# A change to a kernel

A Trainium2 kernel in raw Bass. Each change is traced through the code before it is run; then its result is given, and at the end why.

## The inputs

From the reference program:

~~~python
kernel_name = 'mk_hybrid_d2_jaxref_r8_174a96'
~~~

The reference program's inputs, by name, type and shape:

~~~text
L0_attn_a_x: float32 [2, 1024, 128]
L0_attn_a_Wq: float32 [1024, 128]
L0_attn_a_Wk: float32 [256, 128]
L0_attn_a_Wv: float32 [256, 128]
L0_attn_a_Wo: float32 [128, 1024]
L0_attn_a_qA: float32 [8, 128]
L0_attn_a_qB: float32 [1024, 8]
L0_attn_a_kA: float32 [8, 128]
L0_attn_a_kB: float32 [256, 8]
L0_attn_a_vA: float32 [8, 128]
L0_attn_a_vB: float32 [256, 8]
L0_attn_a_oA: float32 [8, 1024]
L0_attn_a_oB: float32 [128, 8]
L0_attn_b_Wq: float32 [128, 128]
L0_attn_b_bq: float32 [128]
L0_attn_b_Wk: float32 [128, 128]
L0_attn_b_bk: float32 [128]
L0_attn_b_Wv: float32 [128, 128]
L0_attn_b_bv: float32 [128]
L0_attn_b_Wo: float32 [128, 128]
L0_attn_b_bo: float32 [128]
L0_ffn_gate_query: float32 [16, 128]
L0_ffn_log_temp: float32 []
L0_ffn_w1: float32 [16, 128, 512]
L0_ffn_b1: float32 [16, 512]
L0_ffn_w2: float32 [16, 512, 128]
L0_ffn_b2: float32 [16, 128]
L1_attn_a_Wq: float32 [128, 128]
L1_attn_a_Wk: float32 [128, 128]
L1_attn_a_Wv: float32 [128, 128]
L1_attn_a_Wo: float32 [128, 128]
L1_attn_b_time_decay: float32 [128]
L1_attn_b_time_first: float32 [128]
L1_attn_b_time_mix_k: float32 [1, 1, 128]
L1_attn_b_time_mix_v: float32 [1, 1, 128]
L1_attn_b_time_mix_r: float32 [1, 1, 128]
L1_attn_b_W_key: float32 [128, 128]
L1_attn_b_W_value: float32 [128, 128]
L1_attn_b_W_receptance: float32 [128, 128]
L1_attn_b_W_output: float32 [128, 128]
L1_ffn_ln1_w: float32 [128]
L1_ffn_c_attn_w: float32 [128, 384]
L1_ffn_c_proj_w: float32 [128, 128]
L1_ffn_ln2_w: float32 [128]
L1_ffn_router_w: float32 [128, 8]
L1_ffn_w1: float32 [128, 2048]
L1_ffn_w2: float32 [2048, 128]
~~~

## The kernel

This version passes the check below. Parts that the changes do not touch are left out, as marked.

~~~python
from contextlib import ExitStack, contextmanager
import concourse.bass as bass
from concourse import mybir
import numpy as np
F32 = mybir.dt.float32
U32 = mybir.dt.uint32
BF16 = mybir.dt.bfloat16
F32R = mybir.dt.float32r
ALU = mybir.AluOpType
ACT = mybir.ActivationFunctionType
AX = mybir.AxisListType.X
P = 128
B, T = 2, 1024
NT = T // P
TT = B * NT
N = B * T
HALF = 512
MASKED = -1.0e30
NQ, NKV, HD, RANK = 16, 4, 64, 8
REP = NQ // NKV
LORA_SCALE = 16 / RANK
NH, HD8 = 16, 8
L0B_SCALE = 1.0 / np.sqrt(HD8 * 2.0) / 1.5
E0, DFF0, CAP, SINK = 16, 512, 32, 6
POOL_SLOTS = 3
LN_SERIES = 0.01
E1, F1, TOPK = 8, 256, 2
# ... lines 28 to 34 stand in the diff
        if self.names[name] > 1:
            name = f"{name}_{self.names[name]}"
        return self.ctx.enter_context(self.nc.sbuf_tensor(name, shape, dt))
@contextmanager
def phase(S, n_sems):
    sems = S.pool[:n_sems]
    with S.nc.Block() as block:
        yield block, sems
    nums = [s.num for s in sems]
    S.nc.multi_engine_barrier(list(S.nc.engines), sems_to_clear=range(min(nums), max(nums) + 1))
class Chain:
    def __init__(self, eng, sem):
        self.eng, self.sem, self.n = eng, sem, 0
# ... lines 48 to 51 left out
    def wait(self):
        self.eng.wait_ge(self.sem, self.n)
    def link(self, ins):
        self.mark(ins)
        self.wait()
def load(S, pairs):
    with phase(S, 1) as (block, (landed,)):
        @block.sync
        def _(sp):
            for dst, src in pairs:
                sp.dma_start(dst, src).then_inc(landed, 16)
            sp.wait_ge(landed, 16 * len(pairs))
def layer_norm(S, src, wcol=None):
# ... lines 65 to 90 left out
        def _(act):
            act.wait_ge(var_ready, 1)
            act.activation(S.rstd[:], S.rstd[:], ACT.Sqrt).then_inc(std_ready, 1)
            for g in range(TT // 4):
                act.wait_ge(tp_ready, g + 1)
                act.activation(S.XTf[:, g * HALF:(g + 1) * HALF], S.PS[:, g % 2, :], ACT.Copy,
                               scale=1.0 if wcol is None else wcol).then_inc(tp_read, 1)
class Unit:
    def __init__(self, chains, dst, bias=None, add_scale=None, rows=P, func=None, scale=None,
                 row_bias=None):
        self.chains, self.dst, self.bias, self.add_scale, self.rows = chains, dst, bias, add_scale, rows
        self.func, self.scale, self.row_bias = func, scale, row_bias
def products(S, units):
    on_dve = [u.add_scale is not None or u.row_bias is not None or (n % 2 == 0 and u.func is None) for n, u in enumerate(units)]
    before = [sum(on_dve[:n + 1]) for n in range(len(units))]
    def used(u):
        return max(sl.stop for sl, _ in u.chains)
    with phase(S, 3) as (block, (bank_ready, dve_read, act_read)):
# ... lines 109 to 121 left out
        def _(dve):
            for n, u in enumerate(units):
# ... lines 124 to 126 left out
                bank = S.PS[0:u.rows, n % 4, 0:used(u)]
                if u.add_scale is not None:
                    dve.scalar_tensor_tensor(u.dst, bank, u.add_scale, u.dst, ALU.mult, ALU.add).then_inc(dve_read, 1)
                elif u.row_bias is not None:
                    dve.tensor_tensor(u.dst.rearrange("p (t c) -> p t c", c=P), bank.rearrange("p (t c) -> p t c", c=P),
                                      u.row_bias.unsqueeze(1).to_broadcast([P, HALF // P, P]), ALU.add).then_inc(dve_read, 1)
                elif u.scale is not None:
                    dve.tensor_scalar(u.dst, bank, u.scale, None, ALU.mult).then_inc(dve_read, 1)
                elif u.bias is not None:
                    dve.tensor_scalar(u.dst, bank, u.bias, None, ALU.add).then_inc(dve_read, 1)
                else:
                    dve.tensor_copy(u.dst, bank).then_inc(dve_read, 1)
        @block.scalar
        def _(act):
            for n, u in enumerate(units):
# ... lines 142 to 144 left out
                bank = S.PS[0:u.rows, n % 4, 0:used(u)]
                act.activation(u.dst, bank, u.func or (ACT.Identity if u.bias is not None else ACT.Copy),
                               bias=u.bias if u.bias is not None else 0.0,
                               scale=u.scale if u.scale is not None else 1.0).then_inc(act_read, 1)
def channel_units(S, w, dst, src=None, bias=None, func=None, scale=None):
    src = S.XTf if src is None else src
    return [Unit([(slice(0, HALF), [(w, src[:, n * HALF:(n + 1) * HALF])])], dst[:, n * HALF:(n + 1) * HALF],
                 bias=bias, func=func, scale=scale) for n in range(N // HALF)]
def token_units(S, w, dst, src=None, add_scale=None, bias=None):
    src = S.XTf if src is None else src
    units = []
    for g in range(TT // 4):
        chains = [(slice(k * P, (k + 1) * P), [(src[:, (4 * g + k) * P:(4 * g + k + 1) * P], w)]) for k in range(4)]
        units.append(Unit(chains, dst[:, 4 * g:4 * g + 4, :].rearrange("p t c -> p (t c)"), add_scale=add_scale,
                          row_bias=bias))
    return units
def units_of(nk):
    out = []
    for side in range(2):
        js = range(4 * side, 4 * side + 4)
        for kt in range(nk(js[-1])):
            out.append((side, kt, P * next(n for n, j in enumerate(js) if nk(j) > kt)))
    return out
# ... lines 168 to 291 stand in the diff
            def scores(e):
# ... lines 293 to 428 stand in the diff
                        t0 = NT * b + 4 * side
# ... lines 430 to 472 stand in the diff
        def _(pe):
            for g in range(TT // 4):
                for k in range(4):
                    m = pe.transpose(S.PS[:, g, k * P:(k + 1) * P], AO[:, 4 * g + k, :], S.ident[:])
                m.then_inc(turned, 1)
        @block.vector
        def _(dve):
            for g in range(0, TT // 4, 2):
                dve.wait_ge(turned, g + 1)
                dve.tensor_copy(OT[:, g * HALF:(g + 1) * HALF], S.PS[:, g, :]).then_inc(dve_read, 1)
        @block.scalar
        def _(act):
            for g in range(1, TT // 4, 2):
                act.wait_ge(turned, g + 1)
                act.activation(OT[:, g * HALF:(g + 1) * HALF], S.PS[:, g, :], ACT.Copy).then_inc(act_read, 1)
def narrow_attention(S, Q, K, V, nk, tri, use_max):
# ... lines 489 to 504 stand in the diff
def split_b(t):
    return t.rearrange("p (b t) -> p b t", b=B)
RING = 18
def wide_heads(S, Kh, Kl, V, OT):
    PS, total = S.PS, B * REP * NT
    late = 2
    def item(s):
        ps, k = divmod(s, NT)
        return 2 * (ps // 2) + k % 2, 4 * (ps % 2) + k // 2
    with phase(S, 10) as (block, (rows_ready, max_done, exp_done, inv_done, normed, turned, act_copied, dve_copied, pv_done, o_read)):
        def scores(s):
            return PS[:, 2 * (s % 2):2 * (s % 2) + 2, :].rearrange("p a c -> p (a c)")
        @block.tensor
        def _(pe):
            for s in range(total + NT + late + 1):
                if s < total:
                    hh, j = item(s)
                    q, b = S.Qw[:, hh, j * P:(j + 1) * P], hh // REP
                    if s >= 2:
                        pe.wait_ge(exp_done, s - 1)
                    for c0 in (0, HALF):
# ... lines 526 to 529 left out
                if 0 <= t < total:
                    ps, kt = divmod(t, NT)
# ... lines 532 to 541 left out
                if 0 <= v < total:
                    ps, kt = divmod(v, NT)
# ... lines 544 to 592 left out
        def _(pool):
            for s in range(total):
                pool.wait_ge(inv_done, s + 1)
                pool.tensor_scalar(S.Pr[:, s % RING, :], S.Pr[:, s % RING, :], S.rinv4[:, s % 4:s % 4 + 1], None,
                                   ALU.mult).then_inc(normed, 1)
def attention_l0a(S, D):
    with ExitStack() as ctx:
        outer, S.ctx = S.ctx, ctx
        V = S.sb("l0a_v", [P, B, NT, HD])
        Kh, Kl = S.sb("l0a_kh", [P, B, T], F32R), S.sb("l0a_kl", [P, B, T], F32R)
        S.Qw = S.sb("l0a_qw", [P, B * REP, T], F32R)
        S.nmax4, S.rsum4, S.rinv4 = (S.sb(f"l0a_{x}", [P, 4]) for x in ("nmax", "rsum", "rinv"))
# ... lines 605 to 610 left out
        with S.nc.Fori(0, NKV) as g:
# ... lines 612 to 618 left out
            with ExitStack() as S.ctx:
                t_cos, t_sin = S.sb("l0a_tc", [P, 2, HALF]), S.sb("l0a_ts", [P, 2, HALF])
                t_sum, t_hi = S.sb("l0a_sum", [P, 2, HALF]), S.sb("l0a_hi", [P, 2, HALF], F32R)
                jobs = []
                for b in range(B):
                    heads = [(slice(HD * (h % 2), HD * (h % 2 + 1)), S.Qw[0:HD, REP * b + h, :], S.Qw[HD:P, REP * b + h, :])
# ... lines 625 to 646 left out
        S.ctx = outer
def rope_project(S, x, jobs, cosT, sinT, t_cos, t_sin, t_sum, t_hi):
    units = [(job, n) for job in jobs for n in range(T // HALF)]
    with phase(S, 6) as (block, (bank_ready, bank_read, summed, hi_done, lo_done, copied)):
        @block.tensor
        def _(pe):
            for u, ((b, w, ws, scale, targets), n) in enumerate(units):
                if u >= 2:
                    pe.wait_ge(bank_read, 2 * (u - 1))
                xn = x[:, b, n * HALF:(n + 1) * HALF]
                pe.matmul(S.PS[:, 2 * (u % 2), :], w, xn, start=True, stop=True)
                pe.matmul(S.PS[:, 2 * (u % 2) + 1, :], ws, xn, start=True, stop=True).then_inc(bank_ready, 1)
# ... lines 659 to 680 left out
        def _(pool):
            for u, ((b, w, ws, scale, targets), n) in enumerate(units):
                pool.wait_ge(bank_read, 2 * (u + 1))
                if u >= 2:
                    pool.wait_ge(lo_done, u - 1)
                    pool.wait_ge(copied, u - 1)
                pool.tensor_tensor(t_sum[:, u % 2, :], t_cos[:, u % 2, :], t_sin[:, u % 2, :], ALU.add).then_inc(summed, 1)
        @block.scalar
        def _(act):
            for u, ((b, w, ws, scale, targets), n) in enumerate(units):
                act.wait_ge(summed, u + 1)
                act.activation(t_hi[:, u % 2, :], t_sum[:, u % 2, :], ACT.Copy, scale=scale).then_inc(hi_done, 1)
                for ch, hi, lo in targets:
                    ins = act.activation(hi[:, n * HALF:(n + 1) * HALF], t_sum[ch, u % 2, :], ACT.Copy, scale=scale)
                ins.then_inc(copied, 1)
def moe_l0(S, D):
    with ExitStack() as ctx:
        outer, S.ctx = S.ctx, ctx
        tA, dA = S.sb("snk_t", [P, NT, B * E0]), S.sb("snk_d", [P, NT, B * E0])
        R = B * E0
# ... lines 701 to 719 left out
        PS = S.PS
        with phase(S, 9) as (block, (lg, dve_done, to_act, from_act, tp, bc, spread, columns, landed)):
# ... lines 722 to 779 left out
            def _(dve):
# ... lines 781 to 789 left out
                def wide(x):
# ... lines 791 to 890 left out
            def _(pool):
                for s in range(NS - POOL_SLOTS, NS):
                    pool.tensor_scalar(OHT[:, s, :], S.iota[:], idxc[:, s:s + 1], gc[:, s:s + 1],
                                       ALU.is_equal, ALU.mult)
# ... lines 895 to 904 left out
        units = []
# ... lines 906 to 913 left out
        S.ctx = outer
def attention_l0b(S, D):
    with ExitStack() as ctx:
        outer, S.ctx = S.ctx, ctx
        Q, K, V = (S.sb(f"l0b_{x}", [P, N]) for x in "qkv")
        w, bias = S.w["L0_attn_b"], S.b_rows
        with ExitStack() as S.ctx:
# ... lines 921 to 924 left out
            chunks = [(QKt[:, i, NT * b:NT * (b + 1), :], (Q, K)[i][:, b * T:(b + 1) * T]) for i in range(2) for b in range(B)]
            with phase(S, 9) as (block, (squared, summed, rooted, inverse, done, divided, turned, copied, halved)):
# ... lines 927 to 938 left out
                def _(dve):
                    ch = Chain(dve, done)
                    def total(c):
# ... lines 942 to 945 left out
                    for c, (x, out) in enumerate(chunks):
# ... lines 947 to 951 left out
                        heads = x.rearrange("p t (h e) -> p t h e", e=HD8)
# ... lines 953 to 965 left out
                def _(pool):
                    pool.tensor_scalar(half_bo[:], bias[:, 3, :], 0.5, None, ALU.mult).then_inc(halved, 1)
                    pool.wait_ge(halved, 1)
                    pool.tensor_tensor(S.X[:], S.X[:], half_bo[:].unsqueeze(1).to_broadcast([P, TT, P]), ALU.add)
        S.ctx = ctx
        OT = narrow_attention(S, Q, K, V, lambda j: j + 1, "diag", False)
        products(S, token_units(S, w["o"], S.X, src=OT, add_scale=0.5))
        S.ctx = outer
def attention_l1a(S, D):
    with ExitStack() as ctx:
        outer, S.ctx = S.ctx, ctx
        Q, K, V = (S.sb(f"l1a_{x}", [P, N]) for x in "qkv")
# ... lines 978 to 982 left out
        S.ctx = outer
def block_l1(S, D):
    with ExitStack() as ctx:
        outer, S.ctx = S.ctx, ctx
# ... lines 987 to 989 left out
            def _(dve):
                dve.tensor_copy(Y[:], S.XN[:]).then_inc(copied, 1)
        layer_norm(S, Y, wcol=S.ln1[:])
# ... lines 993 to 1000 left out
        S.ctx = ctx
        layer_norm(S, Y, wcol=S.ln2[:])
# ... lines 1003 to 1005 left out
            def _(dve):
                dve.tensor_tensor(S.X[:], S.X[:], Y[:], ALU.add).then_inc(added, 1)
        S.ctx = outer
def moe_l1(S, D, Y):
# ... lines 1010 to 1015 left out
    PS = S.PS
# ... lines 1017 to 1021 left out
        def _(sp):
            load_pair(sp, 0, 0, first)
            sp.wait_ge(first, 32)
        psr = PS[:, 0, 0:TT * E1].rearrange("p (t e) -> p t e", e=E1)
        @block.tensor
        def _(pe):
            for t in range(TT):
                m = pe.matmul(psr[:, t, :], S.XTf[:, t * P:(t + 1) * P], S.w["router"], start=True, stop=True)
            m.then_inc(routed, 1)
        @block.scalar
        def _(act):
            act.wait_ge(shifted, 1)
            act.activation(ex[:], lo[:], ACT.Exp).then_inc(exped, 1)
# ... lines 1035 to 1064 left out
            def _(sp):
                load_pair(sp, 1, body * 2 + 1, landed)
                sp.wait_ge(y_ready, 8)
                load_pair(sp, 0, body * 2 + 2, following)
                sp.wait_ge(landed, 32)
                sp.wait_ge(following, 32)
# ... lines 1071 to 1112 left out
def rwkv(S, D):
    with ExitStack() as ctx:
        outer, S.ctx = S.ctx, ctx
# ... lines 1116 to 1118 left out
        K, V, R = (S.sb(f"rw_{x}", [P, N]) for x in "kvr")
# ... lines 1120 to 1135 left out
            def _(act):
                act.activation(wdec[:], S.tdecay[:], ACT.Exp).then_inc(to_act, 1)
# ... lines 1138 to 1140 left out
            def _(act):
                for i in range(3):
                    act.activation(split_b(mixes[i]), Xs[:, :, 1:T1], ACT.Copy, scale=S.tmix[:, i:i + 1]).then_inc(scaled, 1)
            @block.vector
            def _(dve):
                for i in range(3):
                    dve.wait_ge(scaled, i + 1)
                    out = split_b(mixes[i])
                    dve.scalar_tensor_tensor(out, Xs[:, :, 0:T], om[:, i:i + 1], out, ALU.mult, ALU.add)
        products(S, [unit for name, dst, src in (("k", K, mix), ("v", V, A), ("r", R, Bc))
                     for unit in channel_units(S, S.w["rwkv"][name], dst, src=src, func=ACT.Sigmoid if name == "r" else None)])
# ... lines 1152 to 1205 left out
        S.ctx = outer
SQUARES = ["l0b_q", "l0b_k", "l0b_v", "l0b_o", "l1a_q", "l1a_k", "l1a_v", "l1a_o", "c_proj",
           "rw_k", "rw_v", "rw_r", "rw_o"]
PACKED = [(n, P) for n in SQUARES + ["ident", "hidden", "hidden_t", "group", "ones"]] + [
    ("c_attn", 3 * P), ("router", E1), ("gq", E0), ("ln1", 1), ("ln2", 1), ("tmix", 3),
    ("tdecay", 1), ("tfirst", 1), ("iota", T), ("tokid", NT)]
def program(nc, D, out, layers=range(8)):
    with ExitStack() as ctx:
        S = Stage(nc, ctx)
        S.X, S.XN = S.sb("x_res", [P, TT, P]), S.sb("x_norm", [P, TT, P])
        S.XTf = S.sb("x_norm_t", [P, N])
        S.stats, S.mv, S.rstd = S.sb("ln_stats", [P, TT, 6]), S.sb("ln_mv", [P, TT, 2]), S.sb("ln_rstd", [P, TT])
        S.PS = ctx.enter_context(nc.psum_tensor("psum_banks", [P, 8, HALF], F32))
        packed, c0, at = S.sb("packed", [P, sum(w for _, w in PACKED)]), 0, {}
        for name, w in PACKED:
            at[name], c0 = packed[:, c0:c0 + w], c0 + w
        S.ident, S.group, S.ones, S.iota, S.tokid = (at[x] for x in ("ident", "group", "ones", "iota", "tokid"))
        S.ln1, S.ln2, S.tmix, S.tdecay, S.tfirst = (at[x] for x in ("ln1", "ln2", "tmix", "tdecay", "tfirst"))
        S.gq = at["gq"]
        S.ident_b, S.ones_b, S.tri_q = (S.sb(x, [P, P], BF16) for x in ("ident_b", "ones_b", "tri_q"))
        S.tri_k = S.sb("tri_k", [P, HALF], BF16)
        S.w = {"L0_attn_b": {x: at[f"l0b_{x}"] for x in "qkvo"}, "L1_attn_a": {x: at[f"l1a_{x}"] for x in "qkvo"},
               "c_attn": at["c_attn"], "c_proj": at["c_proj"], "router": at["router"],
               "rwkv": {x: at[f"rw_{x}"] for x in "kvro"}}
        S.b_rows = S.sb("b_rows", [P, 4, P])
        S.ltemp = S.sb("ltemp", [P, 1])
        S.q_parts, S.k_parts = (nc.dram_tensor(n, (B, 3, HD8, NH, T), BF16).ap() for n in ("q_parts", "k_parts"))
# ... lines 1233 to 1237 left out
            def _(dve):
                dve.memset(S.ones_b[:], 1.0)
                dve.tensor_copy(S.ident_b[:], S.ident[:])
                dve.tensor_copy(S.tri_q[:], at["hidden"])
                dve.tensor_copy(S.tri_k.rearrange("p (r q) -> p r q", q=P), at["hidden_t"].unsqueeze(1).to_broadcast([P, 4, P]))
# ... lines 1243 to 1248 left out
            def _(sp):
                sp.dma_start(out.rearrange("(t p) c -> p t c", p=P), S.X[:]).then_inc(stored, 16)
                sp.wait_ge(stored, 16)
# ... lines 1252 to 1255 left out
    half = np.concatenate([np.arange(0, HD, 2), np.arange(1, HD, 2)])
    swap = np.concatenate([half[HD // 2:], half[:HD // 2]])
    cols = []
    for g in range(NKV):
        q, k, v = [], [], []
        for pair in range(2):
# ... lines 1262 to 1264 left out
        for order in (half, swap):
# ... lines 1266 to 1316 left out
~~~

## The check

Each version is built for the chip and then run in the instruction-level simulator with its race detector on. The run must end, and the outputs must be finite and agree with the reference within bounds. A version can fail by a data race, a semaphore race, a deadlock, NaN or inf, wrong values, a read of memory that it has not written, or a refusal by the build. The simulator fills memory that was never written with NaN and refuses most reads of bytes that still belong to an earlier tile.

## Change 1, to the kernel above

~~~diff
--- before.py
+++ after.py
@@ -28,7 +28,7 @@
 class Stage:
     def __init__(self, nc, ctx):
         self.nc, self.ctx = nc, ctx
-        self.pool = [ctx.enter_context(nc.semaphore(f"stage_sem{n}")) for n in range(26)]
+        self.pool = [ctx.enter_context(nc.semaphore(f"stage_sem{n}")) for n in range(27)]
         self.names = {}
     def sb(self, name, shape, dt=F32):
         self.names[name] = self.names.get(name, 0) + 1
@@ -168,124 +168,153 @@
 PBUFS, LAG = 4, 2
 def row_jobs(nk):
     if nk(NT - 1) == 1:
-        return [("window", (i,), 0) for i in range(4)]
-    wide = [("wide", (i,), j) for j in (7, 6, 5, 4) for i in range(4)]
-    small = [("two", (a, a + 1), j) for j in (3, 2) for a in (0, 2)] + [("four", (0, 1, 2, 3), j) for j in (1, 0)]
-    out = []
-    for n, job in enumerate(wide):
-        out.append(job)
-        if n % 3 == 1 and small:
-            out.append(small.pop(0))
-    return out + small
+        return [("window", (i,), side) for side in range(2) for i in range(4)], []
+    return ([("quads", (a, a + 1), 0) for a in (0, 2)] + [("pairs", (i,), 1) for i in range(4)]
+            + [(kind, (i,), j) for kind, j in (("three", 2), ("full", 3)) for i in range(4)],
+            [(kind, (i,), j) for kind, j in (("full", 4), ("full", 5), ("three", 6), ("full", 6), ("full", 7)) for i in range(4)])
 def side_jobs(ng, nu, nk, use_max, lead):
     steps = [[] for _ in range(ng * nu + LAG + 5)]
+    def spread(events, s0, n):
+        for k, e in enumerate(events):
+            steps[s0 + k * n // len(events)].append(e)
     if use_max:
-        per, last = row_jobs(nk), max(1, nu - 3)
+        first, second = row_jobs(nk)
         for g in range(ng):
-            if g < lead:
-                steps[0] += [("rows", g, job) for job in per] + [("turn", g, 0)]
+            jobs = [("rows", g, job) for job in first + second]
+            whole = ("turn", g, (0, 1))
+            if g >= lead:
+                s0 = 1 + (g - lead) * nu
+                late = 3 if g == lead and second else 0
+                spread(jobs, s0 + late, max(1, nu - 2 - late))
+                steps[s0 + max(1, nu - 3)].append(whole)
+            elif second:
+                steps[0] += jobs[:len(first)] + [("turn", g, (0,))]
+                spread(jobs[len(first):], 1, 3)
+                steps[3].append(("turn", g, (1,)))
             else:
-                s0 = 1 + (g - lead) * nu
-                for n, job in enumerate(per):
-                    steps[s0 + n * last // len(per)].append(("rows", g, job))
-                steps[s0 + last].append(("turn", g, 0))
+                steps[0] += jobs + [whole]
     units = units_of(nk)
     for g in range(ng):
         for side in range(2):
-            steps[1 + g * nu + last_unit(units, side) + LAG + 2].append(("divide", g, side))
-    return steps
-def four_heads(S, AO, nk, tri, use_max, SLOTS):
+            steps[1 + g * nu + last_unit(units, side) + LAG + 1].append(("divide", g, side))
+    return [sorted(events, key=lambda e: e[0] != "rows") for events in steps]
+def last_unit(units, side):
+    return max(u for u, x in enumerate(units) if x[0] == side)
+def four_heads(S, Q, K, V, AO, nk, tri, use_max, SLOTS):
     units, PS, nu, ng = units_of(nk), S.PS, len(units_of(nk)), B * NH // 4
     lead = 0 if not use_max else 2 if nu < 4 else 1
     steps = side_jobs(ng, nu, nk, use_max, lead)
     order = [e for events in steps for e in events]
     number = {e: n for n, e in enumerate(order)}
-    last_rows = {g: max((n for n, e in enumerate(order) if e[0] == "rows" and e[1] == g), default=-1) for g in range(ng)}
-    hpe, base, width = (1, 4, 2 * HALF) if use_max else (2, 2, HALF)
-    K = 75 if use_max else 72
+    turns = [e for e in order if e[0] == "turn"]
+    turn_at = {e: k for k, e in enumerate(turns)}
+    last_rows = {e: max(n for n in range(number[e]) if order[n][:2] == ("rows", e[1])) for e in turns}
+    pairs, ring = (2, (4, 5, 6)) if use_max else (3, (6,))
+    rows_of_stack = 75 if use_max else 72
     keys = P * nk(NT - 1)
     n_load = 4 if keys == T else 6
     total = ng * nu
+    second_batch = {(0, 1, 2)[i] if nu < 4 else (1, 4, 7)[i]: i for i in range(3)}
+    chunks = [(split_b(x)[:, b, :], dst, b) for b in range(B) for x, dst in ((Q, S.q_parts), (K, S.k_parts))]
     def masked_units(U):
         return sum(meets(units[V % nu]) for V in range(U + 1))
     def meets(unit):
         side, kt, _ = unit
         return tri == "window" or 4 * side <= kt < 4 * side + 4
-    with phase(S, 19) as (block, sems):
+    def c_landed(e):
+        return 64 * sum(f[1] % SLOTS == e[1] % SLOTS for f in turns[:turn_at[e] + 1])
+    with phase(S, 27) as (block, sems):
         (cols_ready, exp_done, masked, pv_done, evicted, job_ready, job_read, split_done, c_split, c_copied,
-         summed) = sems[:11]
-        loaded, c_loaded = sems[11:15], sems[15:19]
-        def pair(e, w):
-            m = number[e] % 2
-            return PS.rearrange("p a c -> p (a c)")[:, m * width:m * width + w]
-        def c_psum(g):
-            return pair(("turn", g, 0), 64)[0:96, :].bitcast(BF16)
+         summed, part_done, rest_dve, rest_pool, zeroed, v_ready, ones_set) = sems[:17]
+        stored, loaded, c_loaded = sems[17:19], sems[19:23], sems[23:27]
+        def spare(e, w):
+            return PS[:, ring[number[e] % len(ring)], 0:w]
+        def c_psum(e):
+            return spare(e, 64)[0:48 * len(e[2]), :].bitcast(BF16)
         def slot(g, i):
             return 4 * (g % SLOTS) + i
+        def store_part(eng, n, i):
+            dst, b = chunks[n][1:]
+            eng.wait_ge(part_done, 6 * (n // 2) + 2 * i + n % 2 + 1)
+            eng.dma_start(dst[b, i].rearrange("d h t -> h d t"), S.parts[:, n % 2, i, :]).then_inc(stored[b], 16)
         @block.sync
         def _(sp):
             def load_group(g):
+                b, h0 = divmod(4 * g, NH)
                 if g >= SLOTS:
-                    sp.wait_ge(cols_ready, (g - SLOTS + 1) * nu * 4 // hpe)
-                b, h0 = divmod(4 * g, NH)
+                    sp.wait_ge(cols_ready, 2 * nu * (g - SLOTS + 1))
+                sp.wait_ge(stored[b], 16 * 6)
                 at = slice(slot(g, 0), slot(g, 0) + 4)
                 if keys == T:
                     sp.dma_start(S.Kst[0:72, at, :],
                                  S.k_parts[b, :, :, h0:h0 + 4, :].rearrange("j d h t -> (j d) h t").unsqueeze(0).to_broadcast([3, 24, 4, T])).then_inc(loaded[g % SLOTS], 16)
                 else:
                     for copy in range(3):
-                        sp.dma_start(S.Kst[24 * copy:24 * (copy + 1), at, 0:keys],
+                        sp.dma_start(S.Kst[24 * copy:24 * (copy + 1), at, :],
                                      S.k_parts[b, :, :, h0:h0 + 4, 0:keys].rearrange("j d h t -> (j d) h t")).then_inc(loaded[g % SLOTS], 16)
                 for part in range(3):
                     sp.dma_start(S.Qst[24 * part:24 * (part + 1), at, :],
                                  S.q_parts[b, part, :, h0:h0 + 4, :].unsqueeze(0).to_broadcast([3, HD8, 4, T])).then_inc(loaded[g % SLOTS], 16)
-            def load_c(g):
-                sp.wait_ge(c_copied, g + 1)
-                for part in range(3):
-                    sp.dma_start(S.Qst[72 + part:73 + part, slot(g, 0):slot(g, 0) + 4, :],
-                                 S.ct[32 * part:32 * (part + 1), g % 2, :]).then_inc(c_loaded[g % SLOTS], 16)
-            for g in range(min(SLOTS, ng)):
+            def load_c(e):
+                k, g, sides = turn_at[e], e[1], e[2]
+                w = 12 * len(sides)
+                sp.wait_ge(c_copied, k + 1)
+                for i in range(4):
+                    sp.dma_start(S.Qst[72:75, slot(g, i), HALF * sides[0]:HALF * (sides[-1] + 1)],
+                                 S.ct[w * i:w * (i + 1), k % 2, :]).then_inc(c_loaded[g % SLOTS], 16)
+            if use_max:
+                for row in range(72, 75):
+                    sp.dma_start(S.Kst[row:row + 1, :, :], S.ones_b[0:4 * SLOTS * keys // P, :]).then_inc(ones_set, 16)
+            for i in range(3):
+                for n in range(2):
+                    store_part(sp, n, i)
+            for g in range(SLOTS):
                 load_group(g)
+            for e in turns:
+                if e[1] < lead:
+                    load_c(e)
             for g in range(ng):
-                if use_max:
-                    if g == 0:
-                        for early in range(lead):
-                            load_c(early)
-                    if g + lead < ng:
-                        load_c(g + lead)
+                for e in turns:
+                    if e[1] == g + lead and g + lead >= lead:
+                        load_c(e)
                 if g + SLOTS < ng:
                     load_group(g + SLOTS)
         @block.tensor
         def _(pe):
             def cols(U, i):
-                (g, u), n = divmod(U, nu), (4 * U + i) // hpe
+                (g, u), n = divmod(U, nu), (4 * U + i) // 2
                 side, kt, c0 = units[u]
                 if i == 0 and u == 0:
                     pe.wait_ge(loaded[g % SLOTS], 16 * n_load * (g // SLOTS + 1))
-                    if use_max:
-                        pe.wait_ge(c_loaded[g % SLOTS], 48 * (g // SLOTS + 1))
-                if i % hpe == 0 and n >= 2:
-                    pe.wait_ge(exp_done, n - 1)
-                m = pe.matmul(PS[:, base + n % 2 * hpe + i % hpe, c0:HALF], S.Kst[0:K, slot(g, i), kt * P:(kt + 1) * P],
-                              S.Qst[0:K, slot(g, i), side * HALF + c0:(side + 1) * HALF], start=True,
+                if i == 0 and use_max and kt == 0:
+                    pe.wait_ge(c_loaded[g % SLOTS], c_landed(next(e for e in turns if e[1] == g and side in e[2])))
+                    if U == 0:
+                        pe.wait_ge(ones_set, 48)
+                if i % 2 == 0 and n >= pairs:
+                    pe.wait_ge(exp_done, n - pairs + 1)
+                bank = 2 * (n % pairs) + i % 2
+                m = pe.matmul(PS[:, bank, c0:HALF], S.Kst[0:rows_of_stack, slot(g, i), kt * P:(kt + 1) * P],
+                              S.Qst[0:rows_of_stack, slot(g, i), side * HALF + c0:(side + 1) * HALF], start=True,
                               stop=not (use_max and meets(units[u])), skip_group_check=True)
                 if use_max and meets(units[u]):
                     c1 = HALF if tri == "window" else c0 + P
-                    m = pe.matmul(PS[:, base + n % 2 * hpe + i % hpe, c0:c1], S.ident_b[:], S.tri_k[:, 0:c1 - c0], start=False,
+                    m = pe.matmul(PS[:, bank, c0:c1], S.ident_b[:], S.tri_k[:, 0:c1 - c0], start=False,
                                   stop=True, skip_group_check=True)
-                if i % hpe == hpe - 1:
+                if i % 2:
                     m.then_inc(cols_ready, 1)
             def values(U):
                 g, u = divmod(U, nu)
                 side, kt, c0 = units[u]
                 b, h0 = divmod(4 * g, NH)
-                pe.wait_ge(exp_done, 4 * (U + 1) // hpe)
+                pe.wait_ge(exp_done, 2 * (U + 1))
+                if u == 0 and h0 == 0:
+                    pe.wait_ge(v_ready, b + 1)
                 if not use_max and meets(units[u]):
                     pe.wait_ge(masked, masked_units(U))
-                if kt == 0 and g >= 1:
-                    pe.wait_ge(evicted, 2 * (g - 1) + side + 1)
+                if kt == 0 and U:
+                    pe.wait_ge(evicted, 2 * g + side)
                 for i in range(4):
-                    m = pe.matmul(PS[32 * i:32 * (i + 1), 6 + side, c0:HALF], S.Vx[:, NT * b + kt, h0 + i, :],
+                    m = pe.matmul(PS[32 * i:32 * (i + 1), 7, c0:HALF], S.Vx[:, NT * b + kt, h0 + i, :],
                                   S.Pt[:, U % PBUFS, i, c0:HALF], start=kt == 0, stop=u == last_unit(units, side),
                                   skip_group_check=True)
                 m.then_inc(pv_done, 1)
@@ -293,136 +322,187 @@
                 _, g, (kind, heads, j) = e
                 if number[e] == 0 or order[number[e] - 1][:2] != ("rows", g):
                     pe.wait_ge(loaded[g % SLOTS], 16 * n_load * (g // SLOTS + 1))
-                where = pair(e, 2 * HALF)
-                def piece(i, jq, at, w, first):
-                    return pe.matmul(where[:, at:at + w], S.Qst[0:72, slot(g, i), jq * P:(jq + 1) * P],
-                                     S.Kst[0:72, slot(g, i), 0:w], start=first, stop=False, skip_group_check=True)
-                def hide(out, n):
-                    return pe.matmul(out, S.ident_b[:], S.tri_q[:].unsqueeze(1).to_broadcast([P, n, P]), start=False, stop=True,
-                                     skip_group_check=True)
-                if kind == "wide":
-                    w = (j + 1) * P
-                    pe.matmul(where[:, 0:HALF], S.Qst[0:72, slot(g, heads[0]), j * P:(j + 1) * P],
-                              S.Kst[0:72, slot(g, heads[0]), 0:HALF], start=True, stop=True, skip_group_check=True)
-                    pe.matmul(where[:, HALF:w], S.Qst[0:72, slot(g, heads[0]), j * P:(j + 1) * P],
-                              S.Kst[0:72, slot(g, heads[0]), HALF:w], start=True, stop=False, skip_group_check=True)
-                    m = hide(where[:, w - P:w].unsqueeze(1), 1)
-                elif kind == "two":
-                    w = (j + 1) * P
+                bank = spare(e, HALF)
+                def piece(i, jq, at, k0, k1, first):
+                    return pe.matmul(bank[:, at:at + k1 - k0], S.Qst[0:72, slot(g, i), jq * P:(jq + 1) * P],
+                                     S.Kst[0:72, slot(g, i), k0:k1], start=first, stop=False, skip_group_check=True)
+                def hide(out):
+                    return pe.matmul(out, S.ident_b[:], S.tri_q[:].unsqueeze(1).to_broadcast([P, out.shape[1], P]), start=False,
+                                     stop=True, skip_group_check=True)
+                i = heads[0]
+                if kind == "full":
+                    m = piece(i, j, 0, 0, HALF, True)
+                    if j == 3:
+                        m = hide(bank[:, 3 * P:].unsqueeze(1))
+                elif kind == "three":
+                    k0 = (j - 2) * P
+                    piece(i, j, 0, k0, k0 + 3 * P, True)
+                    m = hide(bank[:, 2 * P:3 * P].unsqueeze(1))
+                elif kind == "pairs":
+                    piece(i, 1, 0, 0, 2 * P, True)
+                    piece(i, 5, 2 * P, HALF, HALF + 2 * P, False)
+                    m = hide(bank.rearrange("p (n c) -> p n c", n=2)[:, :, P:])
+                elif kind == "quads":
                     for n, i in enumerate(heads):
-                        piece(i, j, HALF * n, w, True)
-                        m = hide(where[:, HALF * n + w - P:HALF * n + w].unsqueeze(1), 1)
-                elif kind == "four":
-                    w = (j + 1) * P
-                    by = HALF // w
-                    for n0 in range(0, 4, by):
-                        for n in range(n0, n0 + min(by, 4)):
-                            piece(heads[n], j, w * n, w, n == n0)
-                        m = hide(where[:, w * n0:w * n0 + HALF].rearrange("p (n c) -> p n c", c=w)[:, :, w - P:w], by)
+                        piece(i, 0, 2 * P * n, 0, P, n == 0)
+                        piece(i, 4, 2 * P * n + P, HALF, HALF + P, False)
+                    m = hide(bank.rearrange("p (n c) -> p n c", n=4))
                 else:
-                    for side in range(2):
-                        for n in range(4):
-                            piece(heads[0], 4 * side + n, HALF * side + P * n, P, n == 0)
-                        m = hide(where[:, HALF * side:HALF * (side + 1)].rearrange("p (n c) -> p n c", c=P), 4)
+                    for n in range(4):
+                        piece(i, 4 * j + n, P * n, 0, P, n == 0)
+                    m = hide(bank.rearrange("p (n c) -> p n c", n=4))
                 return m
             def side_job(e):
                 n = number[e]
-                if n >= 2:
-                    pe.wait_ge(job_read, n - 1)
+                if n >= len(ring):
+                    pe.wait_ge(job_read, n - len(ring) + 1)
                 if e[0] == "rows":
                     m = scores(e)
                 elif e[0] == "turn":
-                    pe.wait_ge(c_split, e[1] + 1)
-                    m = pe.transpose(c_psum(e[1]), S.cs[:, e[1] % 2].rearrange("p a j -> p (a j)"), S.ident_b[:])
+                    pe.wait_ge(c_split, turn_at[e] + 1)
+                    m = pe.transpose(c_psum(e), S.cs[:, turn_at[e] % 2, 0:48 * len(e[2])], S.ident_b[:])
                 else:
                     out = 2 * e[1] + e[2]
                     pe.wait_ge(evicted, out + 1)
                     for t in range(4):
-                        m = pe.transpose(pair(e, HALF)[:, t * P:(t + 1) * P], S.Oc[:, out % 2, t * P:(t + 1) * P], S.ident[:])
+                        m = pe.transpose(spare(e, HALF)[:, t * P:(t + 1) * P], S.Oc[:, out % 2, t * P:(t + 1) * P], S.ident[:])
                 m.then_inc(job_ready, 1)
             for s, events in enumerate(steps):
                 U = s - 1
-                for i in range(4):
-                    if 0 <= U < total:
-                        cols(U, i)
-                    if i == 1 and 0 <= U - LAG < total:
-                        values(U - LAG)
-                    if i < 3 and i < len(events):
-                        side_job(events[i])
-                for e in events[3:]:
+                mid = sum(e[0] == "rows" for e in events) // 2 if U >= 0 else 0
+                if 0 <= U < total:
+                    cols(U, 0)
+                    cols(U, 1)
+                for e in events[:mid]:
                     side_job(e)
+                if 0 <= U - LAG < total:
+                    values(U - LAG)
+                if 0 <= U < total:
+                    cols(U, 2)
+                    cols(U, 3)
+                for e in events[mid:]:
+                    side_job(e)
+        def evict(eng, V):
+            (g, u), side = divmod(V, nu), units[V % nu][0]
+            if u == last_unit(units, side):
+                out = 2 * g + side
+                eng.wait_ge(pv_done, V + 1)
+                if out >= 2:
+                    eng.wait_ge(job_read, number["divide", (out - 2) // 2, out % 2] + 1)
+                if use_max:
+                    eng.activation(S.Oc[:, out % 2, :], PS[:, 7, :], ACT.Copy).then_inc(evicted, 1)
+                else:
+                    eng.tensor_copy(S.Oc[:, out % 2, :], PS[:, 7, :]).then_inc(evicted, 1)
         @block.scalar
         def _(act):
-            for s in range(len(steps)):
+            def parts(b, i):
+                for n in (2 * b, 2 * b + 1):
+                    if i:
+                        if b == 0:
+                            act.wait_ge(rest_dve, 2 * (i - 1) + n % 2 + 1)
+                        else:
+                            act.wait_ge(rest_pool, 2 * (i - 1) + n % 2 + 1)
+                    elif b:
+                        act.wait_ge(stored[0], 16 * 6)
+                    act.activation(S.parts[:, n % 2, i, :], chunks[n][0], ACT.Copy).then_inc(part_done, 1)
+            for i in range(3):
+                parts(0, i)
+            for s in range(1, total + LAG + 2):
                 U = s - 1
-                if 0 <= U < total:
-                    side, kt, c0 = units[U % nu]
-                    if U >= PBUFS:
-                        act.wait_ge(pv_done, U - PBUFS + 1)
-                    for i in range(0, 4, hpe):
-                        n = (4 * U + i) // hpe
+                if U in second_batch:
+                    parts(1, second_batch[U])
+                for half in range(2):
+                    if U < total:
+                        side, kt, c0 = units[U % nu]
+                        if U >= PBUFS and half == 0:
+                            act.wait_ge(pv_done, U - PBUFS + 1)
+                        n = 2 * U + half
                         act.wait_ge(cols_ready, n + 1)
-                        bank = base + n % 2 * hpe
-                        act.activation(S.Pt[:, U % PBUFS, i:i + hpe, c0:HALF], PS[:, bank:bank + hpe, c0:HALF], ACT.Exp).then_inc(exp_done, 1)
-                V = U - LAG - 1
-                if 0 <= V < total:
-                    (g, u), side = divmod(V, nu), units[V % nu][0]
-                    if u == last_unit(units, side):
-                        out = 2 * g + side
-                        act.wait_ge(pv_done, V + 1)
-                        if out >= 2:
-                            act.wait_ge(job_read, number["divide", (out - 2) // 2, out % 2] + 1)
-                        act.activation(S.Oc[:, out % 2, :], PS[:, 6 + side, :], ACT.Copy).then_inc(evicted, 1)
+                        bank = 2 * (n % pairs)
+                        act.activation(S.Pt[:, U % PBUFS, 2 * half:2 * half + 2, c0:HALF], PS[:, bank:bank + 2, c0:HALF], ACT.Exp).then_inc(exp_done, 1)
+                    if use_max and half == 0 and 0 <= U - LAG < total:
+                        evict(act, U - LAG)
         @block.gpsimd
         def _(pool):
-            if not use_max:
-                for U in range(total):
-                    side, kt, c0 = units[U % nu]
-                    if meets(units[U % nu]):
-                        pool.wait_ge(exp_done, 4 * (U + 1) // hpe)
-                        block_of = S.Pt[:, U % PBUFS, :, c0:c0 + P]
-                        pool.affine_select(block_of, block_of, pattern=[[0, 4], [1, P]], compare_op=ALU.is_ge, fill=0.0, base=0,
-                                           channel_multiplier=-1).then_inc(masked, 1)
+            pool.memset(S.Vx[:], 0.0).then_inc(zeroed, 1)
+            pool.wait_ge(zeroed, 1)
+            pool.memset(S.Vx[:, :, :, HD8:HD8 + 1], 1.0)
+            for b in range(B):
+                pool.tensor_copy(S.Vx[:, NT * b:NT * (b + 1), :, 0:HD8], V[:, b].rearrange("p t (h e) -> p t h e", e=HD8)).then_inc(v_ready, 1)
+            for U in range(total):
+                if U in second_batch:
+                    i = second_batch[U]
+                    for n in (2, 3):
+                        pool.wait_ge(part_done, 6 + 2 * i + n % 2 + 1)
+                        if i < 2:
+                            x = chunks[n][0]
+                            pool.tensor_tensor(x, x, S.parts[:, n % 2, i, :], ALU.subtract).then_inc(rest_pool, 1)
+                        store_part(pool, n, i)
+                side, kt, c0 = units[U % nu]
+                if not use_max and meets(units[U % nu]):
+                    pool.wait_ge(exp_done, 2 * (U + 1))
+                    block_of = S.Pt[:, U % PBUFS, :, c0:c0 + P]
+                    pool.affine_select(block_of, block_of, pattern=[[0, 4], [1, P]], compare_op=ALU.is_ge, fill=0.0, base=0,
+                                       channel_multiplier=-1).then_inc(masked, 1)
         @block.vector
         def _(dve):
             own = Chain(dve, split_done)
-            def parts(g):
-                x, out = S.nmax[:, g % 2].rearrange("p i j -> p (i j)"), S.cs[:, g % 2]
-                dve.wait_ge(job_read, last_rows[g] + 1)
-                own.link(dve.tensor_copy(out[:, 0, :], x))
-                own.link(dve.tensor_tensor(x, x, out[:, 0, :], ALU.subtract))
-                own.link(dve.tensor_copy(out[:, 1, :], x))
-                own.link(dve.tensor_tensor(x, x, out[:, 1, :], ALU.subtract))
-                dve.tensor_copy(out[:, 2, :], x).then_inc(c_split, 1)
-            for events in steps:
+            for i in range(2):
+                for n in range(2):
+                    dve.wait_ge(part_done, 2 * i + n + 1)
+                    x = chunks[n][0]
+                    dve.tensor_tensor(x, x, S.parts[:, n, i, :], ALU.subtract).then_inc(rest_dve, 1)
+            def split_shift(e):
+                k, g, sides = turn_at[e], e[1], e[2]
+                dve.wait_ge(job_read, last_rows[e] + 1)
+                if 1 in sides and nk(NT - 1) > 1:
+                    later = S.nmax[:, g % 2, :, 4:8]
+                    own.link(dve.tensor_tensor(later, later, S.nmax[:, g % 2, :, 8:12], ALU.min))
+                x = S.nmax[:, g % 2, :, 4 * sides[0]:4 * sides[-1] + 4]
+                out = S.cs[:, k % 2, 0:48 * len(sides)].rearrange("p (i a j) -> p i a j", i=4, a=3)
+                for a in range(2):
+                    own.link(dve.tensor_copy(out[:, :, a], x))
+                    own.link(dve.tensor_tensor(x, x, out[:, :, a], ALU.subtract))
+                dve.tensor_copy(out[:, :, 2], x).then_inc(c_split, 1)
+            for s, events in enumerate(steps):
+                V = s - 1 - LAG
+                if not use_max and 0 <= V < total:
+                    evict(dve, V)
                 for e in events:
                     n, (what, g, job) = number[e], e
                     if what == "rows":
                         kind, heads, j = job
+                        i = heads[0]
                         dve.wait_ge(job_ready, n + 1)
-                        w = (j + 1) * P
-                        if kind == "window":
-                            scores, out = pair(e, 2 * HALF).rearrange("p (j k) -> p j k", k=P), S.nmax[:, g % 2, heads[0], :]
-                        elif kind == "two":
-                            scores, out = pair(e, 2 * HALF).rearrange("p (n k) -> p n k", n=2)[:, :, 0:w], S.nmax[:, g % 2, heads[0]:heads[1] + 1, j]
+                        best = S.nmax[:, g % 2]
+                        if kind == "full":
+                            scores, out = spare(e, HALF), best[:, i, j:j + 1]
+                        elif kind == "three":
+                            at = j if j < 4 else j + 4
+                            scores, out = spare(e, 3 * P), best[:, i, at:at + 1]
+                        elif kind == "pairs":
+                            scores, out = spare(e, HALF).rearrange("p (n k) -> p n k", n=2), best[:, i, 1:10:8]
+                        elif kind == "quads":
+                            scores, out = spare(e, HALF).rearrange("p (m n k) -> p m n k", m=2, n=2), best[:, i:i + 2, 0:9:8]
                         else:
-                            scores = pair(e, len(heads) * w).rearrange("p (n k) -> p n k", k=w)
-                            out = S.nmax[:, g % 2, heads[0]:heads[-1] + 1, j]
+                            scores, out = spare(e, HALF).rearrange("p (n k) -> p n k", n=4), best[:, i, 4 * j:4 * j + 4]
                         dve.tensor_reduce(out, scores, AX, ALU.max, negate=True).then_inc(job_read, 1)
-                        if n == last_rows[g]:
-                            parts(g)
+                        for t in turns:
+                            if last_rows[t] == n:
+                                split_shift(t)
                     elif what == "turn":
+                        k = turn_at[e]
                         dve.wait_ge(job_ready, n + 1)
-                        if g >= 2:
-                            dve.wait_ge(c_loaded[(g - 2) % SLOTS], 48 * ((g - 2) // SLOTS + 1))
-                        dve.tensor_copy(S.ct[0:96, g % 2, :], c_psum(g)).then_inc(c_copied, 1)
-                        dve.wait_ge(c_copied, g + 1)
+                        if k >= 2:
+                            dve.wait_ge(c_loaded[turns[k - 2][1] % SLOTS], c_landed(turns[k - 2]))
+                        dve.tensor_copy(S.ct[0:48 * len(job), k % 2, :], c_psum(e)).then_inc(c_copied, 1)
+                        dve.wait_ge(c_copied, k + 1)
                         dve.sem_inc(job_read, 1)
                     else:
                         side, (b, h0) = job, divmod(4 * g, NH)
                         out = 2 * g + side
                         dve.wait_ge(job_ready, n + 1)
-                        bank = pair(e, HALF).rearrange("p (t i r) -> p t i r", i=4, r=32)
+                        bank = spare(e, HALF).rearrange("p (t i r) -> p t i r", i=4, r=32)
                         inv = S.rinv[:, out % 2]
                         dve.reciprocal(inv, bank[:, :, :, HD8]).then_inc(summed, 1)
                         dve.wait_ge(summed, out + 1)
@@ -430,43 +510,6 @@
                         dve.tensor_tensor(AO[:, t0:t0 + 4, HD8 * h0:HD8 * (h0 + 4)].rearrange("p t (i d) -> p t i d", d=HD8),
                                           bank[:, :, :, 0:HD8], inv.unsqueeze(3).to_broadcast([P, 4, 4, HD8]),
                                           ALU.mult).then_inc(job_read, 1)
-def last_unit(units, side):
-    return max(u for u, x in enumerate(units) if x[0] == side)
-def split_heads(S, jobs, V):
-    chunks = [(split_b(x)[:, b, :], dst, b) for x, dst in jobs for b in range(B)]
-    order = [(n, i) for pair in (range(0, 2), range(2, 4)) for i in range(3) for n in pair]
-    made = {ni: k + 1 for k, ni in enumerate(order)}
-    left = {ni: k + 1 for k, ni in enumerate(ni for ni in order if ni[1] < 2)}
-    with phase(S, 4) as (block, (part_done, rest_done, stored, zeroed)):
-        @block.gpsimd
-        def _(pool):
-            pool.memset(S.Vx[:], 0.0).then_inc(zeroed, 1)
-            pool.wait_ge(zeroed, 1)
-            pool.memset(S.Vx[:, :, :, HD8:HD8 + 1], 1.0)
-            for b in range(B):
-                pool.tensor_copy(S.Vx[:, NT * b:NT * (b + 1), :, 0:HD8], V[:, b].rearrange("p t (h e) -> p t h e", e=HD8))
-        @block.scalar
-        def _(act):
-            for n, i in order:
-                if i:
-                    act.wait_ge(rest_done, left[n, i - 1])
-                act.activation(S.parts[:, n, i, :], chunks[n][0], ACT.Copy).then_inc(part_done, 1)
-        @block.vector
-        def _(dve):
-            for n, i in order:
-                if i < 2:
-                    dve.wait_ge(part_done, made[n, i])
-                    xb = chunks[n][0]
-                    dve.tensor_tensor(xb, xb, S.parts[:, n, i, :], ALU.subtract).then_inc(rest_done, 1)
-        @block.sync
-        def _(sp):
-            for row in range(72, 75):
-                sp.dma_start(S.Kst[row:row + 1, :, :], S.ones_b[0:S.Kst.shape[1] * NT, :]).then_inc(stored, 16)
-            for n, i in order:
-                sp.wait_ge(part_done, made[n, i])
-                dst, b = chunks[n][1:]
-                sp.dma_start(dst[b, i].rearrange("d h t -> h d t"), S.parts[:, n, i, :]).then_inc(stored, 16)
-            sp.wait_ge(stored, 16 * (len(order) + 3))
 def turn_tokens(S, AO, OT):
     with phase(S, 3) as (block, (turned, dve_read, act_read)):
         @block.tensor
@@ -489,16 +532,12 @@
     with ExitStack() as ctx:
         outer, S.ctx = S.ctx, ctx
         SLOTS = 4 if len(units_of(nk)) < 4 else 3
-        S.Qst, S.Kst = S.sb("q_stack", [P, 4 * SLOTS, T], BF16), S.sb("k_stack", [P, 4 * SLOTS, T], BF16)
-        S.Vx = S.sb("v_ones", [P, TT, NH, 32])
+        S.Qst, S.Kst = S.sb("q_stack", [P, 4 * SLOTS, T], BF16), S.sb("k_stack", [P, 4 * SLOTS, P * nk(NT - 1)], BF16)
+        S.Vx, S.parts = S.sb("v_ones", [P, TT, NH, 32]), S.sb("parts", [P, 2, 3, T], BF16)
+        S.Pt, S.Oc, S.rinv = S.sb("probs", [P, PBUFS, 4, HALF]), S.sb("o_sum", [P, 2, HALF]), S.sb("sum_inv", [P, 2, 4, 4])
+        S.nmax, S.cs, S.ct = S.sb("neg_max4", [P, 2, 4, 12]), S.sb("c_split4", [P, 2, 96], BF16), S.sb("c_turned4", [P, 2, P], BF16)
         AO = K.rearrange("p (t c) -> p t c", c=P)
-        with ExitStack() as S.ctx:
-            S.parts = S.sb("parts", [P, 4, 3, T], BF16)
-            split_heads(S, [(Q, S.q_parts), (K, S.k_parts)], V.rearrange("p (b t c) -> p b t c", b=B, c=P))
-        with ExitStack() as S.ctx:
-            S.Pt, S.Oc, S.rinv = S.sb("probs", [P, PBUFS, 4, HALF]), S.sb("o_sum", [P, 2, HALF]), S.sb("sum_inv", [P, 2, 4, 4])
-            S.nmax, S.cs, S.ct = S.sb("neg_max4", [P, 2, 4, NT]), S.sb("c_split4", [P, 2, 3, 4 * NT], BF16), S.sb("c_turned4", [P, 2, P], BF16)
-            four_heads(S, AO, nk, tri, use_max, SLOTS)
+        four_heads(S, Q, K, V.rearrange("p (b t c) -> p b t c", b=B, c=P), AO, nk, tri, use_max, SLOTS)
         turn_tokens(S, AO, Q)
         S.ctx = outer
     return Q
~~~

### Trace

1. The hunks, in order.
 - Semaphore pool: 26 to 27.
 - `row_jobs`: kinds quads, pairs, three, full, window, in a `first` and a `second` list.
 - `side_jobs`: a turn may cover one side, and divides come one step earlier.
 - `four_heads`: takes over the part splitting (`parts`, `stored`, `v_ready`). Scores use banks 0-3 or 0-5, side jobs banks 4-6 or 6, and outputs bank 7. `c_loaded` counts 64 per turn, and `evict` runs on ACT or DVE.
 - `scores`, `split_shift` and the reductions: `nmax` has 12 columns.
 - `split_heads`: removed.
 - `narrow_attention`: Kst shrinks to `P * nk(NT - 1)`; `parts` is [P,2,3,T].

2. Semaphores: `sems[:17]`, 17:19, 19:23 and 23:27 make 27, and the first slice unpacks 11 + 6 = 17 names. The pool holds 27.

3. Does the removed phase leave a part unordered? Chunks are n=0 Q b0, 1 K b0, 2 Q b1, 3 K b1. ACT makes (0,0),(1,0) as `part_done` 1,2, then 3,4, then 5,6. DVE waits `2 * i + n + 1`: 1,2,3,4. ACT waits `rest_dve` 1,2 before i=1 and 3,4 before i=2. SP stores wait 1..6, and `stored[0]` reaches 96. For b=1 ACT first waits `stored[0]` 96 before overwriting `parts`, and `rest_dve` 4 was already seen. Pool waits 7,8, subtracts and stores; ACT's next pieces wait `rest_pool` 1,2 and then 3,4. Group 4's load waits `stored[1]` 96. This closes by counts.

4. AO aliases K. Does a divide overwrite K before it is split? Batch 0 divides write columns 0:1024, long after ACT's six pieces, since divide follows `evicted`, `pv_done` and `exp_done`. Batch 1 divides need group 4, whose load needs `stored[1]`. Closed.

5. `Vx`: the zeros are awaited through `zeroed`, then ones and copies follow, with `v_ready` on the copies. Values wait `b + 1` at the first group of each batch. The ones memset precedes the copy on Pool and touches the same partitions on each core, so each core runs it first. That is thin but ordered.

6. Score banks: with max, `pairs` = 2, and n=2 waits `exp_done` 1, n=3 waits 2. Without max, `pairs` = 3, and n=3 waits 1. Side jobs on a ring of 3 have n=3 wait `job_read` 1; on a ring of 1 they have n=1 wait 1. The bank sets are disjoint. The PSUM page of the Trainium skill forbids two engines in one bank and quadrant at once; these waits keep them apart.

7. Bank 7 now serves both sides. `values` at kt 0 waits `evicted >= 2 * g + side`, which is exactly the previous output. Can this deadlock? For previous unit V-1, ACT evicts at U=V+1 after its first half. PE reaches values(V) at U=V+2 after cols halves needing `exp_done` 2V+3, which is that first half. No cycle. The last eviction, V=total-1, falls at U=total+1, inside ACT's range. For no max, DVE evicts at the same step as values. The divide comes one step after eviction on ACT. Closed.

8. Turn loads: 4 DMAs give 64. A whole turn has w=24 rows, 24*128 = 3*1024 elements; a half turn has w=12, 12*128 = 3*512. Could group 0's two turns mix on `c_loaded[0]`? PE waits for 64 at U=0, and turn (0,(1,)) is transposed only in step 3, so its copy and DMA follow that wait. At side 1 it waits for 128. Ones: SLOTS 3, keys 1024 use 96 rows; SLOTS 4, keys 128 use 16; both are within 128.

9. Who writes each `nmax` column in the non-window branch (nk j+1)? The combining line is `tensor_tensor(later, later, S.nmax[:, g % 2, :, 8:12], ALU.min)`, reading columns 4-7 and 8-11 for four heads. Writers:
 - quads: `0:9:8`, columns 0 and 8 (row 0 keys 0:128, row 4 keys 512:640).
 - pairs: `1:10:8`, columns 1 and 9 (row 5 keys 512:768).
 - three j=2: column 2; three j=6: `j + 4` = 10, keys 512:896.
 - full: column j, for j = 3, 4, 5, 6, 7, keys 0:512 each.
 Column 11 should hold row 7 over keys 512:1024. Does any job reach it? `("full", 7)` appears once, and its piece is `piece(i, j, 0, 0, HALF, True)` with output `best[:, i, j:j+1]`, column 7. The window branch writes only 0-7. No memset of `S.nmax` occurs, and the old 8-column tile had no such column. Column 11 has no writer.

10. Is it reached? `split_shift` runs the min when `1 in sides and nk(NT - 1) > 1`, in every causal `use_max` phase, on group 0's second turn and on each later whole turn. The printed l0b call passes False. The l1a and block_l1 calls are among omitted lines; the old wide/two/four causal jobs existed only for a causal call with max, so one is probable.

11. Consequence: column 11 is fresh memory, NaN in the simulator, or bytes left by a freed tensor. The min into column 7 feeds `cs`, `ct`, Qst rows 72:75 and the exponent of row block 7. If the min passed the NaN on, E would show next, but the first defect is the read itself.

12. `evict` for no max copies PSUM to SBUF on DVE, legal. Pool touches only SBUF and DRAM. Slice `[:, :, P:]` on the pairs view is [P,2,128], and hide broadcasts 2. Fine.

13. Space: Qst 24K, Kst 24K, Vx 32K, parts 12K, Pt 32K, Oc 4K, and Q/K/V 24K make about 152K; persistent tiles printed add roughly 42K. That is about 195K against 208K, with no excess shown.

14. Ranking: the splitting, bank and turn protocols close by their counts. The unwritten column 11 is read on every schedule of a causal phase with max, so the forecast is a read of never-written memory, with NaN as the nearest alternative label.

Verdict before the run: it reads memory that it has not written, or goes out of bounds (chance of passing: 9 in 100).

### Result

The version failed with a semaphore race.

~~~text
SemaphoreRace: Pool (I-9483) drains, which waits for semaphore $118 stage_sem18 to reach 192, the software DGE's count for the DMAs it queued on it, but the semaphore is at 96 after being decremented or cleared without a dma_reset: on hardware Pool is still waiting (dma_reset the semaphore before clearing it).
~~~

## Trying a fix

The message names `stage_sem18`, which is `sems[18]`, so `stored[1]`. The change's `store_part(pool, n, i)` queues six DMAs from Pool on it: 6 * 16 = 96 per `four_heads` phase. The barrier closing `phase` clears the semaphore, but the software DGE's own count stays, so after a second phase it expects 192 while the semaphore holds 96. A repair must keep software-DGE DMAs off phase semaphores. SP would do, but its stores would need placing among its loads; ACT makes these parts, so it can issue each pair next to its producer through the hardware DGE. Pool keeps the subtraction. The pool's other printed uses queue no DMA. Separately, step 9 stands: nothing writes column 11, so row 7 over keys 512:1024 gets its job too.

~~~diff
--- before.py
+++ after.py
@@ -172,5 +172,5 @@
     return ([("quads", (a, a + 1), 0) for a in (0, 2)] + [("pairs", (i,), 1) for i in range(4)]
             + [(kind, (i,), j) for kind, j in (("three", 2), ("full", 3)) for i in range(4)],
-            [(kind, (i,), j) for kind, j in (("full", 4), ("full", 5), ("three", 6), ("full", 6), ("full", 7)) for i in range(4)])
+            [(kind, (i,), j) for kind, j in (("full", 4), ("full", 5), ("three", 6), ("full", 6), ("full", 7), ("full", 11)) for i in range(4)])
 def side_jobs(ng, nu, nk, use_max, lead):
     steps = [[] for _ in range(ng * nu + LAG + 5)]
@@ -332,6 +332,7 @@
                 i = heads[0]
                 if kind == "full":
-                    m = piece(i, j, 0, 0, HALF, True)
-                    if j == 3:
+                    k0 = HALF * (j // 8)
+                    m = piece(i, min(j, 7), 0, k0, k0 + HALF, True)
+                    if j % 8 == 3:
                         m = hide(bank[:, 3 * P:].unsqueeze(1))
                 elif kind == "three":
@@ -406,4 +407,7 @@
                         act.wait_ge(stored[0], 16 * 6)
                     act.activation(S.parts[:, n % 2, i, :], chunks[n][0], ACT.Copy).then_inc(part_done, 1)
+                if b:
+                    for n in (2, 3):
+                        store_part(act, n, i)
             for i in range(3):
                 parts(0, i)
@@ -438,5 +442,4 @@
                             x = chunks[n][0]
                             pool.tensor_tensor(x, x, S.parts[:, n % 2, i, :], ALU.subtract).then_inc(rest_pool, 1)
-                        store_part(pool, n, i)
                 side, kt, c0 = units[U % nu]
                 if not use_max and meets(units[U % nu]):
~~~

Pool queues no DMA here any more, so its drain has no software count to meet. ACT's waits of 7 to 12 on `part_done` count only its own earlier pieces, so they cannot deadlock, and SP still waits for all 96 before group 4 loads. The job value 11 fills column 11 and masks the diagonal at 3 * P; it adds four side jobs per group, all numbered through `order`. The main risk is a later fault in phases that the first run never reached. Chance of passing: 77 in 100.

The patched version passed the check.

The pass confirms that stores issued from ACT clear the message (not run on a chip), so the patch cures the fault. "A repair must keep software-DGE DMAs off phase semaphores" is too strong: the message also allows "dma_reset the semaphore before clearing it". ACT now waits for both pieces of a pair and issues their stores among its exponentials; By the counts SP could issue them after the `lead` turns. The column 11 hunks, right by the code, were not run alone.

## Why change 1 failed

The deciding rule comes from the message: the software DGE keeps its own count for a semaphore, and a clear without a `dma_reset` leaves that count standing. The DMA page of the Trainium skill puts DMAs issued from Pool on the software DGE, and those from SP and ACT on the hardware DGE. Before change 1, `split_heads` stored every part from `sp`, so the clear at the end of `phase` met no such count. That a second `four_heads` phase runs rests on omitted lines, but the doubled count fits nothing else printed.

The message says that Pool would still be waiting on hardware, so a chip would hang too; not run.

The trace in hindsight. Step 3 went wrong. It read "Pool waits 7,8, subtracts and stores" and closed the protocol by its counts within one phase, without asking which descriptor generator the new issuer uses or what happens to `stored[1]` when the phase clears it. Step 2 only counted names. The printed `phase` with `sems_to_clear` and the new `eng.dma_start` under `pool` showed the pairing to examine. Step 12 passed Pool on memory legality alone.

Step 7 stands. It speaks of the previous unit V-1, which `evict(act, U - LAG)` with `LAG` = 2 evicts at U = V+1, after the first half that raises `exp_done` to 2V+3. Step 14 repeats the error of step 3 when it says that the splitting protocol closes by its counts, and so the verdict named another fault.

The unwritten column 11 of step 9 holds by the code, and the patched version writes it. The failing run did not report it, and the printed lines do not show whether a causal phase with max came before the stop. The pass does not show that the check would have caught it.

To carry over. When DMAs issued from Pool count on a semaphore that is cleared and then used again by Pool's DMAs, in the same phase or another, check whether anything resets the software DGE's count for that semaphore before the clear.
